# A change to a kernel

A Trainium2 kernel in raw Bass. Each change is traced through the code before it is run; then its result is given, and at the end why.

## The inputs

The reference program's inputs, by name, type and shape:

~~~text
L0_attn_x: float32 [4, 512, 512]
L0_attn_Wq: float32 [512, 512]
L0_attn_Wk: float32 [128, 512]
L0_attn_Wv: float32 [128, 512]
L0_attn_Wo: float32 [512, 512]
L0_ffn_w_fc: float32 [2048, 512]
L0_ffn_w_proj: float32 [512, 2048]
L1_attn_Wq_a: float32 [512, 384]
L1_attn_q_norm_w: float32 [384]
L1_attn_Wq_b: float32 [384, 3072]
L1_attn_Wk_rope: float32 [512, 64]
L1_attn_Wkv_a: float32 [512, 128]
L1_attn_kv_norm_w: float32 [128]
L1_attn_Wkv_b: float32 [128, 4096]
L1_attn_Wo: float32 [2048, 512]
L1_ffn_W1: float32 [7, 512, 512]
L1_ffn_Wg: float32 [7, 512, 512]
L1_ffn_W2: float32 [7, 512, 512]
L1_ffn_Ws1: float32 [512, 512]
L1_ffn_Wsg: float32 [512, 512]
L1_ffn_Ws2: float32 [512, 512]
L1_ffn_gate_w: float32 [512, 7]
L1_ffn_gate_b: float32 [7]
L1_ffn_biases: float32 [7]
~~~

## The kernel

This version passes the check below. Parts that the changes do not touch are left out, as marked.

~~~python
from contextlib import ExitStack, contextmanager
import concourse.bass as bass
import numpy as np
from concourse import mybir
F32 = mybir.dt.float32
F32R = mybir.dt.float32r
ALU = mybir.AluOpType
ACT = mybir.ActivationFunctionType
AX = mybir.AxisListType
P = 128
D = 512
KD = D // P
BATCH, SEQ = 4, 512
TILES = BATCH * SEQ // P
TPB = SEQ // P
# ... lines 16 to 18 left out
    def __init__(self, sem, base=0):
        self.sem, self.base, self.n = sem, base, 0
    def inc(self, instruction, by=1):
        instruction.then_inc(self.sem, by)
        self.n += by
    def wait(self, engine, n=None):
# ... lines 25 to 29 left out
    engine.nop(nofuse=True)
# ... lines 31 to 44 left out
HEADS, GROUPS, HS = 16, 4, 32
PER_GROUP = HEADS // GROUPS
SCORE_OFFSET = [0, 128, 384, 768]
SCORE_COLS = 1280
# ... lines 49 to 55 stand in the diff
        sem = ctx.enter_context(semaphores(nc))
        psum = ctx.enter_context(nc.psum_tensor("a_psum", [P, 8, 512], F32))
        w_hi = sb("a_w_hi", [P, KD, 1280], F32R)
        w_lo = sb("a_w_lo", [P, KD, 1280], F32R)
        WQ, WK, WV, WO = 0, 512, 640, 768
        mask = sb("a_mask", [P, SCORE_COLS])
# ... lines 62 to 73 left out
        masked = sb("a_masked", [P, 2, SCORE_COLS])
        probs = sb("a_probs", [P, 2, SCORE_COLS])
# ... lines 76 to 85 stand in the diff
        weights_lo = sem("a_weights_lo")
# ... lines 87 to 118 left out
        def batches(engine, batch):
            with engine.Fori(0, BATCH - 1) as b:
                batch(b, True)
            batch(BATCH - 1, False)
# ... lines 123 to 128 stand in the diff
                rows = slice(P * k, P * k + P)
# ... lines 130 to 135 stand in the diff
                for g in range(GROUPS):
# ... lines 137 to 142 left out
                for g in range(GROUPS):
                    rows = slice(HS * g, HS * g + HS)
# ... lines 145 to 154 stand in the diff
            pool.memset(v_pad[:], 0.0).then_inc(v_zeroed, 1)
            pool.wait_ge(const_ready, 1)
            with pool.Fori(0, BATCH) as b:
                wait_apart(pool, var_ready, b * TPB + TPB)
                pool.tensor_scalar(ve[:], meanvar[:, :, 1], LN_EPS, None, ALU.add).then_inc(ve_ready, 1)
# ... lines 160 to 162 left out
        def _(act):
            for k in range(KD):
                act.wait_ge(loaded[k], 16 * 4)
                act.activation(w_hi[:, k, :], w_raw[:, k % 2, :], ACT.Copy).then_inc(weights_hi, 1)
# ... lines 167 to 174 left out
            def batch(b, more):
# ... lines 176 to 194 left out
                for s in range(HEADS + 4):
                    if 0 <= s - 2 < HEADS:
                        keep_pt(s - 2)
                    if s < HEADS:
                        if s >= 2:
                            act.wait_ge(turned, b * HEADS + s - 1)
                        for i in range(TPB):
                            act.wait_ge(masked_ready, (b * HEADS + s) * TPB + i + 1)
                            o, n = SCORE_OFFSET[i], P * (i + 1)
                            act.activation(probs[:, s % 2, o:o + n], masked[:, s % 2, o:o + n], ACT.Exp,
                                           bias=low[:, s % 2, i:i + 1], scale=-1.0,
# ... lines 206 to 211 stand in the diff
                    keep_x(b + 1)
            keep_x(0, True)
# ... lines 214 to 224 stand in the diff
                wait_apart(dve, stat_ready, b * TPB + TPB)
                for t in range(TPB):
# ... lines 227 to 232 stand in the diff
            def keep_x_low(b, t):
                dve.wait_ge(xt_hi_ready, b * TPB + (t + 1))
                cols = slice(P * t, P * t + P)
                dve.tensor_tensor(xt_lo[:, :, cols], psum[:, t, :].rearrange("p (k n) -> p k n", k=KD),
                                  xt_hi[:, :, cols].bitcast(F32), ALU.subtract).then_inc(xt_lo_ready, 1)
            def batch(b, more):
                for n, (slot, bank) in enumerate(zip((4, 0, 1, 2, 3), QK_BANKS)):
                    dve.wait_ge(qk_hi_ready, b * 5 + (n + 1))
                    dve.tensor_tensor(qk_lo[:, slot, :], psum[:, bank, :], qk_hi[:, slot, :].bitcast(F32),
                                      ALU.subtract).then_inc(qk_lo_ready, 1)
# ... lines 243 to 265 left out
                def keep_y(g):
                    dve.wait_ge(y_hi_ready, b * GROUPS + g + 1)
                    dve.tensor_tensor(y_lo[:, g, :], psum[:, 6 + g % 2, :], y_hi[:, g, :].bitcast(F32),
                                      ALU.subtract).then_inc(y_lo_ready, 1)
# ... lines 270 to 282 left out
                for t in range(TPB):
                    dve.wait_ge(out_ready, b * TPB + (t + 1))
                    tile = row(x_res, b * TPB + t)
# ... lines 286 to 300 stand in the diff
                    k, (a, c) = chunks[j // 3], ((lhs_hi, rhs_hi), (lhs_hi, rhs_lo), (lhs_lo, rhs_hi))[j % 3]
# ... lines 302 to 307 left out
            def turn_x(b):
                for t in range(TPB):
                    pe.wait_ge(xn_ready, b * TPB + (t + 1))
                    for k in range(KD):
                        ins = pe.transpose(psum[:, t, P * k:P * k + P], xn[:, t, P * k:P * k + P], ident[:])
                    ins.then_inc(xn_turned, 1)
            def batch(b, more):
# ... lines 315 to 320 left out
                def values(t):
                    product(psum[:, V_BANKS[t], P * t:P * t + P], xt(xt_hi, P * t, P), xt(xt_lo, P * t, P),
                            w(w_hi, WV, P), w(w_lo, WV, P), range(KD)).then_inc(projected, 1)
# ... lines 324 to 349 left out
                def mix(h):
# ... lines 351 to 357 left out
                    first = 3 * HS - HS * j
# ... lines 359 to 373 left out
                if more:
                    turn_x(b + 1)
                pe.wait_ge(y_lo_ready, b * GROUPS + GROUPS)
                for t in range(TPB):
# ... lines 378 to 384 stand in the diff
PIECES = 4
Q_MAX = 128.0
BIT_EPS = 1e-6
def tiles_in_steps(engine, step):
# ... lines 389 to 392 left out
            step(j * 2 + (2 + u), u, False, False)
# ... lines 394 to 400 stand in the diff
        sem = ctx.enter_context(semaphores(nc))
        psum = ctx.enter_context(nc.psum_tensor("b_psum", [P, 8, 512], F32))
        FC, PROJ = 0, 1
        TURN_X_BANK, OUT_BANK = 6, 7
# ... lines 405 to 411 stand in the diff
        above = sb("b_above", [P, 2])
# ... lines 413 to 422 left out
        xn = sb("b_xn", [P, 2, D])
# ... lines 424 to 433 left out
        h_scale = sb("b_h_scale", [P, 2, 2])
# ... lines 435 to 441 stand in the diff
        gamma_ready = sem("b_gamma_ready")
        neg_ready = sem("b_neg_ready")
        tern_ready = [sem("b_tern_fc_ready"), sem("b_tern_proj_ready")]
# ... lines 445 to 457 left out
        xq_lo_ready = sem("b_xq_lo_ready")
# ... lines 459 to 475 left out
        added = sem("b_added")
# ... lines 477 to 490 stand in the diff
            pool.memset(minus_half[:], -0.5).then_inc(const_ready, 1)
            pool.wait_ge(const_ready, 2)
            def x_deviation(t, par):
                wait_apart(pool, x_var, t + 1)
                pool.tensor_scalar(x_ve[:, par:par + 1], x_mv[:, par, 1:2], 1.0 + BIT_EPS, BIT_EPS * LN_EPS,
                                   ALU.mult, ALU.add).then_inc(x_ve_ready, 1)
# ... lines 497 to 526 left out
            def step(t, par, first, last):
                nxt = None if last or (isinstance(t, int) and t == TILES - 1) else t + 1
# ... lines 529 to 531 left out
                if not last:
                    h_deviation(t, par)
# ... lines 534 to 546 stand in the diff
                               scale=x_rstd[:, par:par + 1]).then_inc(x_norm, 1)
            def keep_x(t, par):
# ... lines 549 to 551 left out
            def gelu(t, par):
                for s in range(4):
                    act.wait_ge(fc_ready, 4 * t + s + 1)
                    act.activation(h[:, par, 512 * s:512 * s + 512], psum[:, s, :], ACT.Gelu,
                                   scale=gamma[:, FC:FC + 1]).then_inc(gelu_ready, 1)
# ... lines 557 to 560 left out
            def keep_h(t):
                for s in range(4):
                    act.wait_ge(h_turned, 4 * t + s + 1)
                    act.activation(ht_hi[:, 4 * s:4 * s + 4, :],
# ... lines 565 to 573 stand in the diff
                if nxt is not None:
                    normalise_x(nxt, 1 - par)
                if not last:
                    gelu(t, par)
                if not first:
# ... lines 579 to 583 left out
            act.wait_ge(gamma_ready, 3)
            tiles_in_steps(act, step)
# ... lines 586 to 593 stand in the diff
                dve.tensor_scalar(gamma[:, w:w + 1], total, mean, None, ALU.mult).then_inc(gamma_ready, 1)
                dve.tensor_scalar(above[:, w:w + 1], total, 0.5 * mean, 0.5 * BIT_EPS, ALU.mult, ALU.add)\
                   .then_inc(gamma_ready, 1)
                dve.tensor_scalar(below[:, w:w + 1], total, -0.5 * mean, -0.5 * BIT_EPS, ALU.mult, ALU.add)\
                   .then_inc(gamma_ready, 1)
# ... lines 599 to 604 stand in the diff
                        dve.wait_ge(tern_ready[1], k)
                    dve.tensor_scalar(negative[:], raw[:, k, :], below[:, w:w + 1], None, ALU.is_lt)\
                       .then_inc(neg_ready, 1)
                    dve.wait_ge(neg_ready, PIECES * w + k + 1)
                    dve.scalar_tensor_tensor(out=tern[w][:, k, :], in0=raw[:, k, :], scalar=above[:, w:w + 1],
                                             in1=negative[:], op0=ALU.is_gt, op1=ALU.subtract)\
                       .then_inc(tern_ready[w], 1)
            def x_variance(t, par):
                dve.bn_stats(x_stats[:, par, :], row(x_res, t)).then_inc(x_stat, 1)
# ... lines 614 to 621 left out
            def keep_x_low(t, par):
                dve.wait_ge(xq_hi_ready, t + 1)
                dve.tensor_tensor(xq_lo[:, par, :, :], psum[:, TURN_X_BANK, :].rearrange("p (k n) -> p k n", k=KD),
                                  xq_hi[:, par, :, :].bitcast(F32), ALU.subtract).then_inc(xq_lo_ready, 1)
# ... lines 626 to 656 left out
            def add(t):
                dve.wait_ge(proj_ready, t + 1)
                dve.scalar_tensor_tensor(out=row(x_res, t), in0=psum[:, OUT_BANK, :], scalar=gamma[:, PROJ:PROJ + 1],
                                         in1=row(x_res, t), op0=ALU.mult, op1=ALU.add).then_inc(added, 1)
# ... lines 661 to 669 stand in the diff
                other = 1 - par
                if nxt is not None:
                    x_variance(nxt, other)
                if not first:
                    h_peaks(t - 1, other)
                if nxt is not None:
                    x_peaks(nxt, other)
                if not first:
                    h_quantise(t - 1, other)
                    if not (isinstance(t, int) and t == 1):
                        add(t - 2)
                if not last:
                    h_variance(t, par)
                if not first:
                    keep_h_low(t - 1)
                if nxt is not None:
                    keep_x_low(nxt, other)
            tiles_in_steps(dve, step)
            add(TILES - 1)
            dve.wait_ge(added, TILES)
        @block.tensor
        def _(pe):
            def total(w):
                pe.wait_ge(const_ready, 2)
                pe.wait_ge(row_summed, w + 1)
                pe.matmul(psum[:, TURN_X_BANK, 0:1], ones[:], row_sum[:, w:w + 1], start=True, stop=True)\
                  .then_inc(total_ready, 1)
            def turn_x(t, par):
                pe.wait_ge(xq_ready, t + 1)
                for k in range(KD):
                    ins = pe.transpose(psum[:, TURN_X_BANK, P * k:P * k + P], xn[:, par, P * k:P * k + P], ident[:])
                ins.then_inc(x_turned, 1)
            def fc(t, par, first):
                pe.wait_ge(xq_lo_ready, t + 1)
# ... lines 704 to 720 left out
            def proj(t, chunks):
                w = tern[PROJ][:, :, :].rearrange("p a (k n) -> p (a k) n", n=D)
                for k in chunks:
                    if k % 4 == 0:
                        pe.wait_ge(ht_lo_ready, 4 * t + k // 4 + 1)
                    for part in (ht_hi, ht_lo):
                        ins = pe.matmul(psum[:, OUT_BANK, :], part[:, k, :], w[:, k, :],
                                        start=k == 0 and part is ht_hi, stop=k == KF - 1 and part is ht_lo)
                if chunks[-1] == KF - 1:
# ... lines 730 to 739 stand in the diff
                if not last:
                    fc(t, par, first)
                if not first:
                    turn_h(t - 1, 1 - par)
                    if isinstance(t, int) and t == 1:
                        pe.wait_ge(tern_ready[PROJ], PIECES)
# ... lines 746 to 753 left out
L_HEADS = 16
Q_LORA, KV_LORA, NOPE, ROPE, D_V = 384, 128, 128, 64, 128
# ... lines 756 to 789 left out
def latent_projections(nc, x_res, ident, lat_hi, lat_lo, v_hi, v_lo, wqa, wkr, norm_w, key_cos, key_sin,
                       first_raw, first_head):
    with ExitStack() as ctx:
        def sb(name, shape, dt=F32):
            return ctx.enter_context(nc.sbuf_tensor(name, shape, dt))
        sem = ctx.enter_context(semaphores(nc))
        psum = ctx.enter_context(nc.psum_tensor("c_psum", [P, 8, 512], F32))
        X_BANK, Q_BANK, KV_BANK, TURN_BANK = 0, 1, 3, 5
        NQ, NKV = Q_LORA, KV_LORA + ROPE
        w_raw = sb("c_w_raw", [P, KD, NQ + NKV])
        w_hi = sb("c_w_hi", [P, KD, NQ + NKV], F32R)
        w_lo = sb("c_w_lo", [P, KD, NQ + NKV], F32R)
        gain = sb("c_gain", [P, Q_LORA + KV_LORA])
# ... lines 803 to 810 left out
        xn = sb("c_xn", [P, 2, D])
# ... lines 812 to 819 left out
        loaded = sem("c_loaded")
        next_loaded = sem("c_next_loaded")
        w_hi_ready = sem("c_w_hi_ready")
        w_lo_ready = sem("c_w_lo_ready")
# ... lines 824 to 856 left out
        def _(sp):
            sp.dma_start(w_raw[:, :, 0:NQ], wqa.rearrange("(k p) n -> p k n", p=P)).then_inc(loaded, 16)
            sp.dma_start(w_raw[:, :, NQ:NQ + NKV], wkr.rearrange("(k p) n -> p k n", p=P)).then_inc(loaded, 16)
            sp.dma_start(gain[:], norm_w).then_inc(loaded, 16)
            sp.dma_start(cosine[:], key_cos).then_inc(loaded, 16)
            sp.dma_start(sine[:], key_sin).then_inc(loaded, 16)
# ... lines 863 to 865 left out
        def _(pool):
            pool.memset(minus_half[:], -0.5).then_inc(const_ready, 1)
            pool.wait_ge(const_ready, 1)
            def deviation(t, par):
                wait_apart(pool, var_ready, t + 1)
                pool.tensor_scalar(ve[:, par:par + 1], mv[:, par, 1:2], LN_EPS, None, ALU.add).then_inc(ve_ready, 1)
# ... lines 872 to 894 left out
        def _(act):
# ... lines 896 to 903 left out
            def mean_squares(t, par, first):
                act.wait_ge(projected, t + 1)
                for which, (bank, n) in enumerate(((Q_BANK, Q_LORA), (KV_BANK, KV_LORA))):
                    if not first:
                        act.wait_ge(squared, 2 * t + which - 1)
                    act.activation(squares[:, which, 0:n], psum[:, bank + par, 0:n], ACT.Square, scale=float(n) ** -0.5,
                                   accum_out=mean_sq[:, par, which:which + 1]).then_inc(squared, 1)
# ... lines 911 to 917 left out
            act.wait_ge(loaded, 16 * 5)
            for k in range(KD):
                act.activation(w_hi[:, k, :], w_raw[:, k, :], ACT.Copy).then_inc(w_hi_ready, 1)
# ... lines 921 to 934 left out
        def _(dve):
            def statistics(t, par):
                dve.bn_stats(stats[:, par, :], row(x_res, t)).then_inc(stat_ready, 1)
                wait_apart(dve, stat_ready, t + 1)
                dve.bn_aggr(mv[:, par, :], stats[:, par, :]).then_inc(var_ready, 1)
            def keep_x_low(t, par):
                dve.wait_ge(xt_hi_ready, t + 1)
                dve.tensor_tensor(xt_lo[:, par, :, :], psum[:, X_BANK, :].rearrange("p (k n) -> p k n", k=KD),
                                  xt_hi[:, par, :, :].bitcast(F32), ALU.subtract).then_inc(xt_lo_ready, 1)
# ... lines 944 to 969 left out
            def keep_latent_low(t, par):
                dve.wait_ge(v_hi_ready, t + 1)
                dve.tensor_tensor(tile(v_lo, t), latent[:, par, Q_LORA:Q_LORA + KV_LORA],
                                  tile(v_hi, t).bitcast(F32), ALU.subtract).then_inc(v_lo_ready, 1)
                dve.wait_ge(lat_hi_ready, t + 1)
                dve.tensor_tensor(lat_lo[:, :, cols(t)], turned_view(), lat_hi[:, :, cols(t)].bitcast(F32),
                                  ALU.subtract).then_inc(lat_lo_ready, 1)
            statistics(0, 0)
            statistics(1, 1)
            for k in range(KD):
                dve.wait_ge(w_hi_ready, k + 1)
                dve.tensor_tensor(w_lo[:, k, :], w_raw[:, k, :], w_hi[:, k, :].bitcast(F32), ALU.subtract)\
                   .then_inc(w_lo_ready, 1)
# ... lines 983 to 997 left out
        def _(pe):
            def turn_x(t, par):
                pe.wait_ge(xn_ready, t + 1)
                for k in range(KD):
                    ins = pe.transpose(psum[:, X_BANK, P * k:P * k + P], xn[:, par, P * k:P * k + P], ident[:])
                ins.then_inc(xn_turned, 1)
# ... lines 1004 to 1036 left out
def latent_attention(nc, x_res, ident, lat_hi, lat_lo, v_hi, v_lo, w_raw, head_w, causal, rotation):
    with ExitStack() as ctx:
        def sb(name, shape, dt=F32):
            return ctx.enter_context(nc.sbuf_tensor(name, shape, dt))
        sem = ctx.enter_context(semaphores(nc))
# ... lines 1042 to 1127 left out
        def _(act):
# ... lines 1129 to 1148 left out
            def step(s):
# ... lines 1150 to 1160 left out
                if begun(n):
                    for i in range(TPB):
# ... lines 1163 to 1165 left out
                        act.activation(part, part, ACT.Exp, bias=low[:, n.off % 2, i:i + 1], scale=-1.0,
                                       accum_out=rowsum[:, n.off % 2, i:i + 1]).then_inc(exp_ready, 1)
# ... lines 1168 to 1182 left out
        def _(dve):
# ... lines 1184 to 1208 left out
            def step(s):
# ... lines 1210 to 1232 left out
                if begun(e):
                    for i, (bank, c, w) in enumerate(PT_COPIES):
                        dve.wait_ge(pt_hi_ready, e.count(3, i + 1))
                        dve.tensor_tensor(pt_lo[:, c:c + w], psum[:, bank, 0:w], pt_hi[:, c:c + w].bitcast(F32),
                                          ALU.subtract).then_inc(pt_lo_ready, 1)
# ... lines 1238 to 1246 left out
                if begun(o):
                    for i, bank in enumerate(L_OUT_BANKS):
                        dve.wait_ge(out_ready, o.count(TPB, i + 1))
                        if started(o, BATCH):
                            dve.wait_ge(added, o.count(TPB, i + 1 - TPB * BATCH))
                        tile = x_res[:, o.b * TPB + i, :]
                        dve.tensor_tensor(tile, psum[:, bank, :], tile, ALU.add).then_inc(added, 1)
                if begun(s):
# ... lines 1255 to 1260 left out
                    dve.tensor_tensor(q_lo[:, s.off % 2, :], psum[:, L_Q_BANK, :], q_hi[:, s.off % 2, :].bitcast(F32),
                                      ALU.subtract).then_inc(q_lo_ready, 1)
                    dve.wait_ge(z_hi_ready, s.count(1, 1))
                    dve.tensor_tensor(z_lo[:, s.off % 2, :], zf[:], z_hi[:, s.off % 2, :].bitcast(F32),
                                      ALU.subtract).then_inc(z_lo_ready, 1)
# ... lines 1266 to 1383 left out
def mixture_of_experts(nc, x_res, ident, weights, gate_w, gate_b, select_b, constants, slot_in, slot_out):
    with ExitStack() as ctx:
        def sb(name, shape, dt=F32):
            return ctx.enter_context(nc.sbuf_tensor(name, shape, dt))
        sem = ctx.enter_context(semaphores(nc))
# ... lines 1389 to 1391 left out
        raw = sb("e_raw", [P, 3, KD, D])
        w_hi = sb("e_w_hi", [P, 2, 3, KD, D], F32R)
        w_lo = sb("e_w_lo", [P, 2, 3, KD, D], F32R)
# ... lines 1395 to 1479 left out
        x_turned = sem("e_x_turned")
        xt_hi_ready = sem("e_xt_hi_ready")
        xt_lo_ready = sem("e_xt_lo_ready")
        w_hi_ready = sem("e_w_hi_ready")
        w_lo_ready = sem("e_w_lo_ready")
        up_made = sem("e_up_made")
        gated_ready = sem("e_gated_ready")
        product_ready = sem("e_product_ready")
# ... lines 1488 to 1539 left out
        def _(sp):
# ... lines 1541 to 1548 left out
            sp.wait_ge(xn_stored, 16 * BATCH)
            def load(s):
                if not (isinstance(s, int) and s == 0):
                    sp.wait_ge(x_turned, s)
                sp.dma_start(xs[:], slot_in[bass.ds(s * P, P), :]).then_inc(xs_loaded, 16)
            def store(s):
                sp.wait_ge(ys_ready, s - (HALF - 1))
                sp.dma_start(slot_out[bass.ds((s - HALF) * P, P), :], ys[:]).then_inc(ys_stored, 16)
# ... lines 1557 to 1569 left out
        def _(pool):
            for m in range(3):
                pool.dma_start(raw[:, m], weights[0, m].rearrange("(k p) n -> p k n", p=P)).then_inc(w_loaded[m], 16)
# ... lines 1573 to 1576 left out
            for b in range(BATCH):
# ... lines 1578 to 1580 left out
                pool.tensor_scalar(ve[:], mv[:, :, 1], LN_EPS, None, ALU.add).then_inc(ve_ready, 1)
                pool.wait_ge(ve_ready, b + 1)
# ... lines 1583 to 1588 stand in the diff
                    source = weights[bass.ds(n, 1), m].rearrange("a (k p) n -> p (a k) n", p=P)
                    pool.dma_start(raw[:, m], source).then_inc(w_loaded[m], 16)
            load_weights(1)
            pool.wait_ge(xn_stored, 16 * BATCH)
# ... lines 1593 to 1620 left out
        def _(act):
# ... lines 1622 to 1632 left out
            for b in range(BATCH):
# ... lines 1634 to 1646 left out
                if b < 3:
                    act.wait_ge(w_loaded[b], 16)
                    act.activation(w_hi[:, 0, b], raw[:, b], ACT.Copy).then_inc(w_hi_ready, 1)
# ... lines 1650 to 1655 left out
            def split(n):
                for m in range(3):
                    act.wait_ge(w_loaded[m], n * 16 + 16)
                    act.activation(matrix(w_hi, n, m), raw[:, m], ACT.Copy).then_inc(w_hi_ready, 1)
# ... lines 1660 to 1677 left out
        def _(dve):
# ... lines 1679 to 1687 left out
            dve.tensor_tensor(g_lo[:], g_raw[:], g_hi[:].bitcast(F32), ALU.subtract).then_inc(g_lo_ready, 1)
            def statistics(b):
                for i in range(TPB):
                    dve.bn_stats(stats[:, i, :], x_res[:, TPB * b + i, :]).then_inc(stat_ready, 1)
# ... lines 1692 to 1709 left out
            dve.wait_ge(logits_turned, BATCH)
            made = psum[:, LOGIT_BANK, 0:TILES * EXPERTS].rearrange("p (t e) -> p t e", e=EXPERTS)[:, :, 0:ROUTED]
            done(dve.tensor_reduce(top[:], made, AX.X, ALU.max))
            dve.tensor_tensor(logits[:], made, over_experts(top[:]), ALU.subtract).then_inc(centred_ready, 1)
# ... lines 1714 to 1733 left out
            done(dve.tensor_reduce(total[:, 0, :], proba[:], AX.X, ALU.add))
            done(dve.reciprocal(total[:, 1, :], total[:, 0, :]))
            done(dve.tensor_tensor(proba[:], proba[:], over_experts(total[:, 1, :]), ALU.mult))
            own.inc(dve.memset(nth[:, :, 0:1], 0.0))
# ... lines 1738 to 1747 stand in the diff
            done(dve.tensor_tensor(fills[:], count, full, ALU.is_gt))
            done(dve.tensor_reduce(slots_of[:], fills[:], AX.X, ALU.add))
# ... lines 1750 to 1772 left out
            done(dve.tensor_reduce(turn[:], started[:], AX.X, ALU.add))
            done(dve.tensor_tensor(fresh[:, 0, 1:SLOTS], turn[:, 1:SLOTS], turn[:, 0:SLOTS - 1], ALU.subtract))
            done(dve.memset(fresh[:, 0, 0:1], 0.0))
            done(dve.scalar_tensor_tensor(out=fresh[:, 1, :], in0=turn[:], scalar=1.0, in1=fresh[:, 0, :],
                                          op0=ALU.add, op1=ALU.mult))
            dve.tensor_copy(turn_of[:], turn[:]).then_inc(turns_ready, 1)
            dve.tensor_copy(next_of[:], fresh[:, 1, :]).then_inc(turns_ready, 1)
            def keep_x_low(s):
                dve.wait_ge(xt_hi_ready, s + 1)
                dve.tensor_tensor(xt_lo[:], chunks(X_BANK), xt_hi[:].bitcast(F32), ALU.subtract)\
                   .then_inc(xt_lo_ready, 1)
            def split(n):
                for m in range(3):
                    dve.wait_ge(w_hi_ready, n * 3 + (m + 1))
                    dve.tensor_tensor(matrix(w_lo, n, m), raw[:, m], matrix(w_hi, n, m).bitcast(F32), ALU.subtract)\
                       .then_inc(w_lo_ready, 1)
            def combine(s):
# ... lines 1790 to 1793 left out
                for j in range(2):
                    dve.wait_ge(gathered[j], (i + 1) * (16 * TOP_K))
                    tile = x_res[:, bass.ds(i * 2 + j, 1), :].rearrange("p a n -> p (a n)")
                    for c in range(TOP_K):
                        dve.scalar_tensor_tensor(out=tile, in0=rows[:, j, c, :],
                                                 scalar=share_now[:, TOP_K * j + c:TOP_K * j + c + 1], in1=tile,
                                                 op0=ALU.mult, op1=ALU.add).then_inc(combined, 1)
                        dve.wait_ge(combined, i * (2 * TOP_K) + (TOP_K * j + c + 1))
            def step(s, now, before, kind):
# ... lines 1803 to 1808 left out
                if kind in ("first half", "second half"):
                    dve.wait_ge(out_made, s)
                    t = s - 1 if kind == "first half" else s - (LAST_HALF + 1 - HALF)
                    dve.tensor_tensor(row(x_res, t), psum[:, OUT_BANK, :], row(x_res, t), ALU.add).then_inc(added, 1)
# ... lines 1813 to 1823 left out
        def _(pe):
# ... lines 1825 to 1864 left out
            def turn_x(s):
                pe.wait_ge(xs_loaded, s * 16 + 16)
                for k in range(KD):
                    ins = pe.transpose(psum[:, X_BANK, P * k:P * k + P], xs[:, P * k:P * k + P], ident[:])
                ins.then_inc(x_turned, 1)
            def step(s, now, before, kind):
                if now is not None:
                    n = turn_at(pe, s, now)
                    pe.wait_ge(xt_lo_ready, s + 1)
                    pe.wait_ge(w_lo_ready, n * 3 + 2)
# ... lines 1875 to 1881 left out
                if before is not None:
                    n = turn_at(pe, s - 1, before)
                    pe.wait_ge(ht_lo_ready, s)
                    pe.wait_ge(w_lo_ready, n * 3 + 3)
# ... lines 1886 to 1889 left out
                if now is not None:
                    pe.wait_ge(product_ready, s + 1)
                    for k in range(KD):
                        ins = pe.transpose(psum[:, H_BANK, P * k:P * k + P], product[:, P * k:P * k + P], ident[:])
                    ins.then_inc(h_turned, 1)
            pe.wait_ge(gt_lo_ready, TILES)
# ... lines 1896 to 1913 stand in the diff
            def _(pool):
# ... lines 1915 to 1933 stand in the diff
                sp.wait_ge(slots_cleared, 16 * (BATCH + 1))
        early.close()
        with ExitStack() as latents:
            lat_hi = latents.enter_context(nc.sbuf_tensor("lat_hi", [P, SLABS, TOKENS], F32R))
            lat_lo = latents.enter_context(nc.sbuf_tensor("lat_lo", [P, SLABS, TOKENS], F32R))
# ... lines 1939 to 1945 left out
        with nc.Block() as block:
            @block.sync
            def _(sp):
# ... lines 1949 to 1951 left out
                sp.wait_ge(stored, 16 * BATCH)
def window_mask():
# ... lines 1954 to 1956 left out
    m = np.where(seen, 0.0, MASKED).astype(np.float32)
    return np.concatenate([m[P * t:P * t + P, :P * (t + 1)] for t in range(TPB)], axis=1)
def rotary():
    freq = (np.float32(1.0) / np.float32(10000.0) ** (np.arange(0, ROPE, 2, dtype=np.float32) / np.float32(ROPE)))
# ... lines 1961 to 1966 stand in the diff
    e = np.arange(ROUTED)
    c[:, K_EARLIER:K_EARLIER + RANKS] = (e[None, :] < e[:, None]).reshape(-1)
    c[:, K_FILLS:K_FILLS + TILES] = P * np.arange(TILES)
    c[:, K_SLOT:K_SLOT + SLOTS] = np.arange(SLOTS)
    return c
def head_weights(wq_b, wkv_b, wo):
    wq = wq_b.reshape(Q_LORA, L_HEADS, NOPE + ROPE)
# ... lines 1974 to 1979 left out
def kernel(**inputs):
# ... lines 1981 to 1985 left out
    wq = a["L0_attn_Wq"].T.reshape(D, GROUPS, PER_GROUP, HS).transpose(0, 2, 1, 3).reshape(D, D)
    tri = _np.where(_np.arange(P)[None, :] <= _np.arange(P)[:, None], 0.0, MASKED)
    experts = _np.stack([_np.concatenate([a["L1_ffn_" + s][None], a["L1_ffn_" + r], a["L1_ffn_" + s][None]])
                         for r, s in (("W1", "Ws1"), ("Wg", "Wsg"), ("W2", "Ws2"))], axis=1)
    arrays = {
# ... lines 1991 to 1997 stand in the diff
                                   (P, Q_LORA + KV_LORA)),
        "c_cos": cos.reshape(TPB, P, ROPE).transpose(1, 0, 2), "c_sin": sin.reshape(TPB, P, ROPE).transpose(1, 0, 2),
        "c_heads": head_weights(a["L1_attn_Wq_b"], a["L1_attn_Wkv_b"], a["L1_attn_Wo"]),
        "c_causal": _np.concatenate([_np.zeros((P, SEQ - P)), tri], axis=1).astype(_np.float32),
        "c_rotation": _np.concatenate([cos.T, sin.T], axis=0),
# ... lines 2003 to 2016 left out
~~~

## The check

Each version is built for the chip and then run in the instruction-level simulator with its race detector on. The run must end, and the outputs must be finite and agree with the reference within bounds. A version can fail by a data race, a semaphore race, a deadlock, NaN or inf, wrong values, a read of memory that it has not written, or a refusal by the build. The simulator fills memory that was never written with NaN and refuses most reads of bytes that still belong to an earlier tile.

## Change 1, to the kernel above

~~~diff
--- before.py
+++ after.py
@@ -49,7 +49,7 @@
 SCORE_PLACE = [(0, 0), (1, 0), (0, 128), (2, 0)]
 PT_PLACE = [(3, 0), (4, 0), (5, 0), (4, 384)]
 PT_OFFSET = [0, 512, 1024, 896]
-def window_attention(nc, x_res, ident, wq, wk, wv, wo, mask_dram, clear=None):
+def window_attention(nc, x_res, ident, x, identity, wq, wk, wv, wo, mask_dram, next_weights, piece_sum, clear):
     with ExitStack() as ctx:
         def sb(name, shape, dt=F32):
             return ctx.enter_context(nc.sbuf_tensor(name, shape, dt))
@@ -76,10 +76,15 @@
         probs_t = sb("a_probs_t", [P, 2, SCORE_COLS])
         w_raw = masked
         xn = sb("a_xn", [P, TPB, D])
+        flat_xn = xn[:, :, :].rearrange("p t n -> p (t n)")
         low = sb("a_low", [P, 2, TPB])
         rowsum = sb("a_rowsum", [P, 2, TPB])
         rinv = sb("a_rinv", [P, 2, TPB])
         y_hi, y_lo = xt_hi, xt_lo
+        x_first_loaded = sem("a_x_first_loaded")
+        x_rest_loaded = sem("a_x_rest_loaded")
+        piece_loaded = sem("a_piece_loaded")
+        piece_summed = sem("a_piece_summed")
         loaded = [sem(f"a_loaded{k}") for k in range(KD)]
         mask_loaded = sem("a_mask_loaded")
         weights_hi = sem("a_weights_hi")
@@ -123,6 +128,8 @@
         block = ctx.enter_context(nc.Block())
         @block.sync
         def _(sp):
+            sp.dma_start(x_res[:, 0:TPB, :], x[0].rearrange("(t p) n -> p t n", p=P)).then_inc(x_first_loaded, 16)
+            sp.dma_start(ident[:], identity).then_inc(x_first_loaded, 16)
             for k in range(KD):
                 if k >= 2:
                     sp.wait_ge(weights_lo, k - 1)
@@ -130,6 +137,8 @@
                 for w, lo, hi in ((wq, WQ, WK), (wk, WK, WV), (wv, WV, WO), (wo, WO, WO + D)):
                     sp.dma_start(w_raw[:, k % 2, lo:hi], w[rows, :]).then_inc(loaded[k], 16)
             sp.dma_start(mask[:], mask_dram).then_inc(mask_loaded, 16)
+            sp.dma_start(x_res[:, TPB:TILES, :], x[1:BATCH].rearrange("b (t p) n -> p (b t) n", p=P))\
+              .then_inc(x_rest_loaded, 16)
             with sp.Fori(0, BATCH) as b:
                 sp.wait_ge(qk_hi_ready, b * 5 + 1)
                 sp.wait_ge(qk_lo_ready, b * 5 + 1)
@@ -145,10 +154,13 @@
                     for c, part in enumerate((qk_hi, qk_hi, qk_lo)):
                         sp.dma_start(q_stack[HS * c:HS * c + HS, g, :, :].bitcast(F32),
                                      part[rows, 0:4, :].bitcast(F32)).then_inc(q_stacked[g], 16)
-                if clear:
-                    clear(sp, b)
-            if clear:
-                clear(sp, BATCH)
+                for j in range(2):
+                    if j:
+                        sp.wait_ge(piece_summed, b * 2 + 1)
+                    sp.dma_start(flat_xn, next_weights[bass.ds(b * 2 + j, 1)].rearrange("a p n -> p (a n)"))\
+                      .then_inc(piece_loaded, 16)
+                clear(sp, b)
+            clear(sp, BATCH)
         @block.gpsimd
         def _(pool):
             pool.memset(minus_half[:], -0.5).then_inc(const_ready, 1)
@@ -206,6 +218,11 @@
                                            accum_out=rowsum[:, s % 2, i:i + 1]).then_inc(exp_ready, 1)
                     if s == 1:
                         keep_v((2, 3))
+                    if s in (6, 12):
+                        n = (6, 12).index(s)
+                        act.wait_ge(piece_loaded, b * 32 + 16 * (n + 1))
+                        act.activation(flat_xn, flat_xn, ACT.Abs, accum_out=piece_sum[:, bass.ds(b * 2 + n, 1)])\
+                           .then_inc(piece_summed, 1)
                     if s >= PER_GROUP + 3 and (s - 3) % PER_GROUP == 0:
                         keep_y((s - 3) // PER_GROUP - 1)
                 if more:
@@ -214,11 +231,6 @@
             batches(act, batch)
         @block.vector
         def _(dve):
-            for k in range(KD):
-                dve.wait_ge(weights_hi, k + 1)
-                dve.tensor_tensor(w_lo[:, k, :], w_raw[:, k % 2, :], w_hi[:, k, :].bitcast(F32), ALU.subtract)\
-                   .then_inc(weights_lo, 1)
-            dve.wait_ge(mask_loaded, 16)
             def statistics(b):
                 for t in range(TPB):
                     dve.bn_stats(stats[:, t, :], row(x_res, b * TPB + t)).then_inc(stat_ready, 1)
@@ -227,6 +239,8 @@
                     dve.bn_aggr(meanvar[:, t, :], stats[:, t, :]).then_inc(var_ready, 1)
             def normalise_x(b):
                 dve.wait_ge(rstd_ready, b + 1)
+                if not (isinstance(b, int) and b == 0):
+                    dve.wait_ge(piece_summed, b * 2)
                 for t in range(TPB):
                     dve.tensor_scalar(xn[:, t, :], row(x_res, b * TPB + t), meanvar[:, t, 0:1], rstd[:, t:t + 1],
                                       ALU.subtract, ALU.mult).then_inc(xn_ready, 1)
@@ -286,15 +300,21 @@
                     dve.tensor_tensor(tile, psum[:, 4 + t, :], tile, ALU.add).then_inc(added, 1)
                     if more:
                         keep_x_low(b + 1, t)
+            dve.wait_ge(x_first_loaded, 32)
             statistics(0)
             normalise_x(0)
+            for k in range(KD):
+                dve.wait_ge(weights_hi, k + 1)
+                dve.tensor_tensor(w_lo[:, k, :], w_raw[:, k % 2, :], w_hi[:, k, :].bitcast(F32), ALU.subtract)\
+                   .then_inc(weights_lo, 1)
+            dve.wait_ge(mask_loaded, 16)
+            dve.wait_ge(x_rest_loaded, 16)
             for t in range(TPB):
                 keep_x_low(0, t)
             batches(dve, batch)
             dve.wait_ge(added, TILES)
         @block.tensor
         def _(pe):
-            pe.wait_ge(weights_lo, KD)
             def product(out, lhs_hi, lhs_lo, rhs_hi, rhs_lo, chunks):
                 n = 3 * len(chunks)
                 for j in range(n):
@@ -378,7 +398,9 @@
                     product(psum[:, 4 + t, :], lambda k: y_hi[:, k, P * t:P * t + P],
                             lambda k: y_lo[:, k, P * t:P * t + P], w(w_hi, WO, D), w(w_lo, WO, D), range(GROUPS))\
                         .then_inc(out_ready, 1)
+            pe.wait_ge(x_first_loaded, 32)
             turn_x(0)
+            pe.wait_ge(weights_lo, KD)
             batches(pe, batch)
 FF = 4 * D
 KF = FF // P
@@ -394,7 +416,7 @@
     step(TILES - 2, 0, False, False)
     step(TILES - 1, 1, False, False)
     step(TILES, TILES % 2, False, True)
-def ternary_mlp(nc, x_res, ident, w_fc, w_proj):
+def ternary_mlp(nc, x_res, ident, weights, piece_sum):
     with ExitStack() as ctx:
         def sb(name, shape, dt=F32):
             return ctx.enter_context(nc.sbuf_tensor(name, shape, dt))
@@ -405,7 +427,6 @@
         raw = sb("b_raw", [P, PIECES, FF])
         negative = sb("b_negative", [P, FF])
         tern = [sb("b_tern_fc", [P, PIECES, FF], F32R), sb("b_tern_proj", [P, PIECES, FF], F32R)]
-        piece_sum = sb("b_piece_sum", [P, 2, PIECES])
         row_sum = sb("b_row_sum", [P, 2])
         ones = sb("b_ones", [P, P])
         gamma = sb("b_gamma", [P, 2])
@@ -435,7 +456,6 @@
         ht_hi = sb("b_ht_hi", [P, KF, P], F32R)
         ht_lo = sb("b_ht_lo", [P, KF, P], F32R)
         loaded = [sem(f"b_loaded{k}") for k in range(PIECES)]
-        summed = sem("b_summed")
         const_ready = sem("b_const_ready")
         row_summed = sem("b_row_summed")
         total_ready = sem("b_total_ready")
@@ -477,14 +497,11 @@
         block = ctx.enter_context(nc.Block())
         @block.sync
         def _(sp):
-            fc = w_fc.rearrange("(k p) n -> k p n", p=P)
-            proj = w_proj.rearrange("(a k p) n -> a p k n", p=P, k=KF // PIECES)
             for k in range(PIECES):
-                sp.dma_start(raw[:, k, :], fc[k]).then_inc(loaded[k], 16)
+                sp.dma_start(raw[:, k, :], weights[k]).then_inc(loaded[k], 16)
             for k in range(PIECES):
                 sp.wait_ge(tern_ready[FC], k + 1)
-                sp.dma_start(raw[:, k, :].rearrange("p (k n) -> p k n", k=KF // PIECES), proj[k])\
-                  .then_inc(loaded[k], 16)
+                sp.dma_start(raw[:, k, :], weights[PIECES + k]).then_inc(loaded[k], 16)
         @block.gpsimd
         def _(pool):
             pool.memset(ones[:], 1.0).then_inc(const_ready, 1)
@@ -534,13 +551,6 @@
             tiles_in_steps(pool, step)
         @block.scalar
         def _(act):
-            def absolute_sums(w):
-                for k in range(PIECES):
-                    act.wait_ge(loaded[k], 16 * (w + 1))
-                    if w or k:
-                        act.wait_ge(summed, PIECES * w + k)
-                    act.activation(negative[:], raw[:, k, :], ACT.Abs, accum_out=piece_sum[:, w, k:k + 1])\
-                       .then_inc(summed, 1)
             def normalise_x(t, par):
                 act.wait_ge(x_shift_ready, t + 1)
                 act.activation(xn[:, par, :], row(x_res, t), ACT.Identity, bias=x_shift[:, par:par + 1],
@@ -565,9 +575,6 @@
                                    psum[:, 4 + s % 2, :].rearrange("p (k n) -> p k n", k=4), ACT.Copy)\
                        .then_inc(ht_hi_ready, 1)
             normalise_x(0, 0)
-            absolute_sums(FC)
-            act.wait_ge(tern_ready[FC], PIECES)
-            absolute_sums(PROJ)
             keep_x(0, 0)
             def step(t, par, first, last):
                 nxt = None if last or (isinstance(t, int) and t == TILES - 1) else t + 1
@@ -586,8 +593,8 @@
         @block.vector
         def _(dve):
             def thresholds(w):
-                dve.wait_ge(summed, PIECES * (w + 1))
-                dve.tensor_reduce(row_sum[:, w:w + 1], piece_sum[:, w, :], AX.X, ALU.add).then_inc(row_summed, 1)
+                dve.tensor_reduce(row_sum[:, w:w + 1], piece_sum[:, PIECES * w:PIECES * w + PIECES], AX.X, ALU.add)\
+                   .then_inc(row_summed, 1)
                 dve.wait_ge(total_ready, w + 1)
                 mean = 1.0 / (D * FF)
                 total = psum[:, TURN_X_BANK, 0:1]
@@ -599,6 +606,7 @@
                 dve.wait_ge(gamma_ready, 3 * (w + 1))
             def ternary(w):
                 for k in range(PIECES):
+                    dve.wait_ge(loaded[k], 16 * (w + 1))
                     if k or w:
                         dve.wait_ge(tern_ready[0], k if w == 0 else PIECES)
                     if w and k:
@@ -661,9 +669,9 @@
             x_variance(0, 0)
             x_peaks(0, 0)
             thresholds(FC)
+            thresholds(PROJ)
             ternary(FC)
             keep_x_low(0, 0)
-            thresholds(PROJ)
             ternary(PROJ)
             def step(t, par, first, last):
                 nxt = None if last or (isinstance(t, int) and t == TILES - 1) else t + 1
@@ -730,10 +738,9 @@
                     ins.then_inc(proj_ready, 1)
             total(FC)
             pe.wait_ge(gamma_ready, 3)
-            turn_x(0, 0)
-            pe.wait_ge(xq_lo_ready, 1)
             total(PROJ)
             pe.wait_ge(gamma_ready, 6)
+            turn_x(0, 0)
             pe.wait_ge(tern_ready[FC], PIECES)
             def step(t, par, first, last):
                 nxt = None if last or (isinstance(t, int) and t == TILES - 1) else t + 1
@@ -1583,6 +1590,10 @@
                 if b >= 2:
                     pool.wait_ge(xn_ready, TPB * (b - 1))
                 pool.tensor_tensor(rstd[:, b % 2, :], ve[:], minus_half[:], ALU.pow).then_inc(rstd_ready, 1)
+            for m in range(3):
+                pool.wait_ge(w_hi_ready, m + 1)
+                pool.tensor_tensor(w_lo[:, 0, m], raw[:, m], w_hi[:, 0, m].bitcast(F32), ALU.subtract)\
+                    .then_inc(w_lo_ready, 1)
             def load_weights(n):
                 for m in range(3):
                     pool.wait_ge(w_lo_ready, n * 3 + (m - 2))
@@ -1738,10 +1749,6 @@
             for e in range(1, ROUTED):
                 own.wait(dve)
                 own.inc(dve.tensor_tensor(nth[:, :, e:e + 1], nth[:, :, e - 1:e], picks[:, :, e - 1:e], ALU.add))
-            for m in range(3):
-                dve.wait_ge(w_hi_ready, m + 1)
-                dve.tensor_tensor(w_lo[:, 0, m], raw[:, m], w_hi[:, 0, m].bitcast(F32), ALU.subtract)\
-                   .then_inc(w_lo_ready, 1)
             dve.wait_ge(counted, 1)
             full = table[:, K_FILLS:K_FILLS + TILES].unsqueeze(1).broadcast_to([P, ROUTED, TILES])
             count = psum[:, COUNT_BANK, 0:ROUTED].unsqueeze(2).broadcast_to([P, ROUTED, TILES])
@@ -1896,18 +1903,18 @@
             turn_x(0)
             pe.wait_ge(turns_ready, 2)
             steps(pe, step)
-def program(nc, x, a_wq, a_wk, a_wv, a_wo, a_mask, b_fc, b_proj, c_wqa, c_wkr, c_gain, c_cos, c_sin, c_heads,
+def program(nc, x, a_wq, a_wk, a_wv, a_wo, a_mask, b_weights, c_wqa, c_wkr, c_gain, c_cos, c_sin, c_heads,
             c_causal, c_rotation, d_weights, d_gate_w, d_gate_b, d_select_b, d_constants, identity, out):
     with ExitStack() as ctx:
         x_res = ctx.enter_context(nc.sbuf_tensor("x_res", [P, TILES, D], F32))
         ident = ctx.enter_context(nc.sbuf_tensor("ident", [P, P], F32))
-        x_loaded = ctx.enter_context(nc.semaphore("x_loaded"))
         stored = ctx.enter_context(nc.semaphore("stored"))
         zeroed = ctx.enter_context(nc.semaphore("zeroed"))
         slots_cleared = ctx.enter_context(nc.semaphore("slots_cleared"))
         slot_in = nc.dram_tensor("slot_in", [SLOTS * P, D], F32).ap()
         slot_out = nc.dram_tensor("slot_out", [ROUTED_SLOTS * P, D], F32).ap()
         early = ctx.enter_context(ExitStack())
+        piece_sum = early.enter_context(nc.sbuf_tensor("piece_sum", [P, 2 * PIECES], F32))
         zeros = early.enter_context(nc.sbuf_tensor("zeros", [P, D // 2], F32))
         with nc.Block() as block:
             @block.gpsimd
@@ -1915,19 +1922,15 @@
                 pool.memset(zeros[:], 0.0).then_inc(zeroed, 1)
             @block.sync
             def _(sp):
-                for b in range(BATCH):
-                    sp.dma_start(x_res[:, TPB * b:TPB * b + TPB, :], x[b].rearrange("(t p) n -> p t n", p=P))\
-                      .then_inc(x_loaded, 16)
-                sp.dma_start(ident[:], identity).then_inc(x_loaded, 16)
                 sp.wait_ge(zeroed, 1)
-                sp.wait_ge(x_loaded, 16 * (BATCH + 1))
         each = ROUTED_SLOTS // BATCH
         def clear_slots(sp, b):
             n = each if not isinstance(b, int) else ROUTED_SLOTS - BATCH * each
             rows = slot_in[bass.ds(b * (each * P) + HALF * P, n * P), :].rearrange("(p r) (a m) -> p (r a) m", p=P, a=2)
             sp.dma_start(rows, zeros[:].unsqueeze(1).broadcast_to([P, 2 * n, D // 2])).then_inc(slots_cleared, 16)
-        window_attention(nc, x_res, ident, a_wq, a_wk, a_wv, a_wo, a_mask, clear_slots)
-        ternary_mlp(nc, x_res, ident, b_fc, b_proj)
+        window_attention(nc, x_res, ident, x, identity, a_wq, a_wk, a_wv, a_wo, a_mask, b_weights, piece_sum,
+                         clear_slots)
+        ternary_mlp(nc, x_res, ident, b_weights, piece_sum)
         with nc.Block() as block:
             @block.sync
             def _(sp):
@@ -1961,6 +1964,10 @@
     angle = np.outer(np.arange(SEQ, dtype=np.float32), freq.astype(np.float32)).astype(np.float32)
     c, s = np.cos(angle), np.sin(angle)
     return np.concatenate([c, c], axis=1), np.concatenate([-s, s], axis=1)
+def ternary_pieces(w_fc, w_proj):
+    fc = w_fc.T.reshape(PIECES, P, FF)
+    proj = w_proj.T.reshape(PIECES, KF // PIECES, P, D).transpose(0, 2, 1, 3).reshape(PIECES, P, FF)
+    return np.concatenate([fc, proj])
 def slot_constants():
     c = np.zeros((P, K_COLS), np.float32)
     c[:, K_BEFORE:K_BEFORE + P] = np.arange(P)[:, None] < np.arange(P)[None, :]
@@ -1991,7 +1998,7 @@
         "x": a["L0_attn_x"],
         "a_wq": wq, "a_wk": a["L0_attn_Wk"].T, "a_wv": a["L0_attn_Wv"].T, "a_wo": a["L0_attn_Wo"].T,
         "a_mask": window_mask(),
-        "b_fc": a["L0_ffn_w_fc"].T, "b_proj": a["L0_ffn_w_proj"].T,
+        "b_weights": ternary_pieces(a["L0_ffn_w_fc"], a["L0_ffn_w_proj"]),
         "c_wqa": a["L1_attn_Wq_a"],
         "c_wkr": _np.concatenate([a["L1_attn_Wkv_a"], a["L1_attn_Wk_rope"]], axis=1),
         "c_gain": _np.broadcast_to(_np.concatenate([a["L1_attn_q_norm_w"], a["L1_attn_kv_norm_w"]]),
~~~

### Trace

1. The diff, hunk by hunk.
 - Signature: `window_attention` takes `x`, `identity`, `next_weights`, `piece_sum`, `clear`.
 - Names: `flat_xn` views `xn` as [128, 2048]; four new semaphores.
 - SP head: batch 0 of x and `ident` load on `x_first_loaded`; batches 1 to 3 load on `x_rest_loaded`.
 - SP loop: two piece DMAs per batch into `flat_xn`, then `clear`.
 - ACT: at s = 6 and 12, Abs over `flat_xn` with a sum into `piece_sum`.
 - DVE and PE: x work moves ahead of the weight waits; `normalise_x` waits on `piece_summed`.
 - MLP: sums removed, `weights[k]` loads, new `loaded` waits, both `thresholds` and both totals grouped.
 - Experts: first three `w_lo` subtractions move from DVE to Pool.
 - Program and host: `b_weights`, `piece_sum`, and no early x load.

2. Who writes x before its reads? `x_first_loaded` gets 16 from x batch 0 and 16 from `ident`. DVE and PE wait for 32, the full sum of both DMAs, so no partial completion can meet it. `x_rest_loaded` has one DMA and DVE waits for 16 before `batches`. Its source, `x[1:BATCH]` as `p (b t) n`, has a b stride of 4 t strides, so (b t) merges into 12 rows; the destination is slots 4 to 15. Closed by `dve.wait_ge(x_rest_loaded, 16)`.

3. Startup cycle? SP issues x and `ident` without a wait, then k = 0 and 1. DVE runs `statistics(0)`, Pool makes `ve` (lines 160 to 162, presumably making rstd, are left out), and DVE normalises. For b = 0 the new wait is skipped. DVE then subtracts for k = 0 to 3, and SP's k = 2 and 3 wait for `weights_lo` 1 and 2. PE turns x into banks 0 to 3, then waits `weights_lo` 4. Nothing before `normalise_x(0)` needs a weight. `w_raw` aliases `masked`, not `xn`, and DVE first writes `masked` after its own subtractions, which follow ACT's reads through `weights_hi`. No cycle appears.

4. May piece 0 overwrite `xn` while PE still reads it? SP waits `qk_hi_ready` at b*5+1 first. That increment comes after a projection on PE, and PE turned all of x(b) before the projection. The Trainium skill (TensorE page) states that MATMULs start and complete in program order. The chain closes for b = 0, for b = 1 and for b = 3.

5. Piece counts. At b = 0, loads give 16, ACT s = 6 waits 0+16 and raises `piece_summed` to 1; SP waits 1 and loads again; ACT s = 12 waits 32 and raises to 2. At b = 1: 48, 3, 64, 4. At b = 3: 112, 7, 128, 8. Can two piece DMAs be in flight on `piece_loaded`? The second waits `piece_summed`. The next batch's first waits `qk_hi_ready` of that batch, which ACT raises after its s = 12 wait. One at a time, so every wait has one meeting.

6. ACT works in place on 2048 elements, which is 4*512, and writes `piece_sum` column 2b+n, columns 0 to 7 of 8. Is Abs available? The ScalarE page puts abs in every table set. `next_weights` index 2b+j uses the same numbering.

7. Can `normalise_x(b + 1)` collide with a piece? It waits `piece_summed` at 2(b+1): 2 for x(1), 6 for x(3), the value after s = 12 of the preceding batch. The data hazard closes. Can it block? ACT at s = 12 first needs `masked_ready` of head 12 from DVE. If DVE called `normalise_x(b + 1)` before producing head 12's masked scores, both would wait for ever. The call site is in lines left out. What is printed is that ACT calls `keep_x(b + 1)` and PE `turn_x(b + 1)` at the ends of their batches; the call itself stays unproved.

8. SP blocking at `piece_summed` b*2+1: are any DMAs needed by heads 0 to 6 behind it? Stack DMAs stand above; only piece 1 and `clear` follow. `slots_cleared` still gets five DMAs, matching `16 * (BATCH + 1)`.

9. Is `piece_sum` complete before the MLP block? The last sum precedes ACT's later `keep_y` copies; DVE waits `y_hi_ready`, PE waits `y_lo_ready`, and DVE's closing `added` wait follows. ACT is strict FIFO. Ordered.

10. MLP bank 6, `TURN_X_BANK`. PE writes total 1, waits `gamma_ready` 3, writes total 2, waits 6, then turns x. DVE performs FC (3 increments) and PROJ (6), with each total read before the next write. DVE's `keep_x_low(0, 0)` follows, and the first `fc` waits `xq_lo_ready` 1; step 0 begins with `fc`, so the removed PE wait for 1 is covered there. `turn_x(0, 0)` depends on `xq_ready`, and the printed `x_peaks(0, 0)` on DVE comes before both thresholds. No cycle is printed.

11. `raw` and `negative`. DVE waits `loaded[k]` at 16, then 32; the second load waits `tern_ready[FC]` k+1, after both reads. `negative` loses its ACT writer and keeps DVE's waits on `tern_ready`. Columns 0 to 3 are FC and 4 to 7 PROJ, matching batches 0-1 and 2-3.

12. Host layout: fc reshapes 512 rows to (4, 128); proj reshapes 2048 rows to (4, 4, 128, 512) and transposes to a, p, k, n, then flattens to 2048. Both equal the old DMA views. Space: 32 bytes move from one tensor to another in the MLP, and 32 are new in attention.

13. Pool subtraction. Operands are in SBUF, so legal on that account. Pool waits `w_hi_ready` 1, 2, 3; ACT raises these in b = 0 to 2, needing rstd that Pool made in its earlier loop. Pool's b = 3 waits `xn_ready` 8, which does not need `w_lo`. `load_weights(1)` then waits `w_lo_ready` 1, 2, 3, raised by Pool itself. No cycle.

14. `w_lo_ready` now has two incrementers: Pool for 1 to 3, DVE from 4. Could DVE's first come before Pool's third? DVE needs `w_hi_ready` 4, ACT needs `w_loaded[0]` 32, and Pool issues that DMA after a wait of only 1, but behind all three subtractions in its queue. The GPSIMD page warns that cores may run ahead into the next instruction, so this is not a strict completion order. A firmer order exists once DVE has waited `out_made` 1, because PE first waited `w_lo_ready` 3. Where DVE calls `split(1)` is left out. A small semaphore-race risk remains.

15. Removed DVE lines: the last `nth` add keeps `own.inc`, and the next printed operations go through `done`, whose body is left out. `count` still has `counted`.

16. Weighing. No printed line shows a fault. The open places are the `normalise_x(b + 1)` call site (deadlock) and the two incrementers of `w_lo_ready` (semaphore race), neither certain. The riskiest new access is the piece DMA into `xn`, closed by SP's `qk_hi_ready` wait and by `dve.wait_ge(piece_summed, b * 2)`. A pass is the forecast.

Verdict before the run: it passes the check (chance of passing: 76 in 100).

### Result

The version failed with a semaphore race.

~~~text
SemaphoreRace: DVE (I-11291) increments semaphore 132:e_w_lo_ready from 3 to 4 and is not ordered after Pool (I-10419)'s wait for it >= 3, which can be met by Pool (I-10413) (incremented it to 3) and also by this update: on hardware the wait may pass after either.
~~~

## Trying a fix

Step 14 found this fault: DVE's update of `e_w_lo_ready` from 3 to 4 is the first in its `split(1)`, and Pool's wait for 3 is the one for m = 2 in `load_weights(1)`. DVE itself must first wait for Pool's three increments.

~~~diff
--- before.py
+++ after.py
@@ -1785,4 +1785,5 @@
             dve.tensor_copy(turn_of[:], turn[:]).then_inc(turns_ready, 1)
             dve.tensor_copy(next_of[:], fresh[:, 1, :]).then_inc(turns_ready, 1)
+            dve.wait_ge(w_lo_ready, 3)
             def keep_x_low(s):
                 dve.wait_ge(xt_hi_ready, s + 1)
~~~

Every DVE increment of `w_lo_ready` now follows Pool's first three, so it is ordered after the increments that Pool's waits for 1 to 3 and PE's waits for 2 and 3 count. The counts are unchanged and no space is added. Pool's subtractions need ACT's `w_hi_ready` 1 to 3, which DVE formerly waited for even earlier, so a new cycle is unlikely. A second fault in a left-out line remains the main risk. Chance of passing: 88 in 100.

The patched version passed the check.

The pass confirms that DVE's wait for 3 supplies the missing order; the patched version was not run on a chip. It cures the fault and keeps the subtractions on Pool. It gives up overlap between Pool's three subtractions and DVE's work behind the wait. "DVE itself must first wait" is too strong: `pool.wait_ge(w_lo_ready, 3)` before `load_weights(1)` would also order it. Placing the update in `split(1)` rests on a left-out call.

## Why change 1 failed

For a wait for at least a count, an uncounted increment is safe when ordered after the wait, or after the increments that the wait counted. It races when ordered after neither and the wait can also be met by it in place of an increment that the wait counted; this is how the race check works. Pool's DMA for m = 0 goes out after a wait for only 1, so the chain through ACT to DVE carried neither order. Before the change DVE made every increment of `w_lo_ready`, and its own sequence supplied the second order.

Harm on a chip is unclear (not run). It would need DVE's update before Pool's third, letting the m = 2 DMA overwrite `raw` under the subtraction. The place of DVE's `split(1)` call is not printed.

The trace in hindsight. Step 14 reached the right semaphore, the right chain ("Pool issues that DMA after a wait of only 1") and the right question: whether DVE's first increment could come before Pool's third.

Its "firmer order" through `out_made` and PE's wait for 3 would have been enough, because it puts DVE after all the increments that Pool's wait counts. But it holds only if DVE calls `split(1)` after that wait, and the call is left out; the run shows that no such order stood. The printed lines supplied no other edge, so calling the remainder a "small semaphore-race risk" weighed it too lightly. Step 16 then listed it as an open place, but said "No printed line shows a fault" and forecast a pass.

Step 13 checked the same waits only for a cycle. The other open place, the `normalise_x(b + 1)` call, was not the reported fault. The repair leaves it alone and the patched version passed.

To carry over. When a change moves some increments of a semaphore to another engine, take each wait on that semaphore and check that every increment the wait does not count is ordered after the wait, or after the increments that it counts. A DMA issued between two waits can start a chain that carries neither order for the later wait.
